# Final FFN layer norm: pre-centred W2 and b2 with a known row mean, and the variance moved from Vector bn_stats to a Scalar square-and-sum

A Trainium2 kernel in raw Bass, reviewed for correctness before it was run.

## The reference

~~~python
import numpy as np
import jax
import jax.numpy as jnp
def _softmax(x, axis=-1):
    return jax.nn.softmax(x, axis=axis)
def _gelu(x):
    return jax.nn.gelu(x, approximate=True)
def _silu(x):
    return jax.nn.silu(x)
def _sigmoid(x):
    return jax.nn.sigmoid(x)
def _layernorm(x, axis=-1, eps=1e-05):
    m = jnp.mean(x, axis=axis, keepdims=True)
    v = jnp.var(x, axis=axis, keepdims=True)
    return (x - m) / jnp.sqrt(v + eps)
def _scatter_add(tgt, idx, src, axis=0):
    return tgt.at[idx].add(src)
def _segment_sum(src, seg, n):
    return jax.ops.segment_sum(src, seg, n)
kernel_name = 'mk_gnn_ffn_d1_gnn_r32_d356f4'
def setup_inputs(seed: int=0):
    np.random.seed(seed)
    _w = jnp.asarray
    def _rec_inputs():
        import jax
        import jax.numpy as jnp
        _gk = jax.random.key(seed)
        x = -0.0002117 + 1 * jax.random.normal(jax.random.fold_in(_gk, 1), (10000, 512), jnp.float32)
        src = jax.random.randint(jax.random.fold_in(_gk, 2), (10000,), 0, 10000, jnp.int32)
        dst = jnp.minimum((10000 * jax.random.uniform(jax.random.fold_in(_gk, 3), (10000,)) ** 2.0).astype(jnp.int32), 9999)
        _o = jnp.argsort(dst, stable=True)
        src = src[_o]
        dst = dst[_o]
        return (x, src, dst)
    x, src, dst = _rec_inputs()
    def _L0_gnn_setup():
        import jax, jax.numpy as jnp
        import numpy as np
        N_NODES = 50000
        N_EDGES = 25000
        D = 512
        N_LAYERS = 3
        EPS = 1e-12
        key = jax.random.key(seed)
        ks = jax.random.split(key, 6)
        x = jax.random.normal(ks[0], (N_NODES, D), dtype=jnp.float32)
        src = jax.random.randint(ks[1], (N_EDGES,), 0, N_NODES, dtype=jnp.int64)
        dst = jax.random.randint(ks[2], (N_EDGES,), 0, N_NODES, dtype=jnp.int64)
        scale = 1.0 / np.sqrt(D)
        W_self = jax.random.normal(ks[3], (N_LAYERS, D, D), dtype=jnp.float32) * scale
        W_neigh = jax.random.normal(ks[4], (N_LAYERS, D, D), dtype=jnp.float32) * scale
        b = jax.random.normal(ks[5], (N_LAYERS, D), dtype=jnp.float32) * 0.01
        return {'x': x, 'src': src, 'dst': dst, 'W_self': W_self, 'W_neigh': W_neigh, 'b': b}
    _L0_gnn_all = _L0_gnn_setup()
    _L0_gnn_in = {k: v for k, v in _L0_gnn_all.items() if k in ('W_self', 'W_neigh', 'b')}
    del _L0_gnn_all
    def _L0_ffn_setup():
        import jax, jax.numpy as jnp
        import numpy as np
        EPS = 1e-05
        TOP_K = 2
        def layer_norm(x, g, b):
            m = x.mean(-1, keepdims=True)
            v = ((x - m) ** 2).mean(-1, keepdims=True)
            return (x - m) / jnp.sqrt(v + EPS) * g + b
        key = jax.random.key(seed)
        ks = jax.random.split(key, 8)
        B, S, D, E, H = (8, 512, 512, 8, 64)
        x = jax.random.normal(ks[0], (B, S, D), dtype=jnp.float32)
        Wg = jax.random.normal(ks[1], (D, E), dtype=jnp.float32) * 0.02
        W1 = jax.random.normal(ks[2], (E, D, H), dtype=jnp.float32) * 0.02
        b1 = jnp.zeros((E, H), dtype=jnp.float32)
        W2 = jax.random.normal(ks[3], (E, H, D), dtype=jnp.float32) * 0.02
        b2 = jnp.zeros((E, D), dtype=jnp.float32)
        ln_g = jnp.ones((D,), dtype=jnp.float32)
        ln_b = jnp.zeros((D,), dtype=jnp.float32)
        out_g = jnp.ones((D,), dtype=jnp.float32)
        out_b = jnp.zeros((D,), dtype=jnp.float32)
        return {'x': x, 'Wg': Wg, 'W1': W1, 'b1': b1, 'W2': W2, 'b2': b2, 'ln_g': ln_g, 'ln_b': ln_b, 'out_g': out_g, 'out_b': out_b}
    _L0_ffn_all = _L0_ffn_setup()
    _L0_ffn_in = {k: v for k, v in _L0_ffn_all.items() if k in ('Wg', 'W1', 'b1', 'W2', 'b2', 'ln_g', 'ln_b', 'out_g', 'out_b')}
    del _L0_ffn_all
    return {'x': x, 'src': src, 'dst': dst, 'L0_gnn_W_self': _L0_gnn_in['W_self'], 'L0_gnn_W_neigh': _L0_gnn_in['W_neigh'], 'L0_gnn_b': _L0_gnn_in['b'], 'L0_ffn_Wg': _L0_ffn_in['Wg'], 'L0_ffn_W1': _L0_ffn_in['W1'], 'L0_ffn_b1': _L0_ffn_in['b1'], 'L0_ffn_W2': _L0_ffn_in['W2'], 'L0_ffn_b2': _L0_ffn_in['b2'], 'L0_ffn_ln_g': _L0_ffn_in['ln_g'], 'L0_ffn_ln_b': _L0_ffn_in['ln_b'], 'L0_ffn_out_g': _L0_ffn_in['out_g'], 'L0_ffn_out_b': _L0_ffn_in['out_b']}
def reference(x, src, dst, L0_gnn_W_self, L0_gnn_W_neigh, L0_gnn_b, L0_ffn_Wg, L0_ffn_W1, L0_ffn_b1, L0_ffn_W2, L0_ffn_b2, L0_ffn_ln_g, L0_ffn_ln_b, L0_ffn_out_g, L0_ffn_out_b):
    import jax
    import jax.numpy as jnp
    def _L0_gnn_ref(x, src, dst, W_self, W_neigh, b):
        import jax, jax.numpy as jnp
        import numpy as np
        N_NODES = 50000
        N_EDGES = 25000
        D = 512
        N_LAYERS = 3
        EPS = 1e-12
        n = x.shape[0]
        deg = jax.ops.segment_sum(jnp.ones_like(dst, dtype=x.dtype), dst, num_segments=n)
        deg = jnp.maximum(deg, 1.0)[:, None]
        h = x
        for l in range(N_LAYERS):
            h_neigh = jax.ops.segment_sum(h[src], dst, num_segments=n) / deg
            rst = h @ W_self[l] + h_neigh @ W_neigh[l] + b[l]
            rst = jax.nn.relu(rst)
            nrm = jnp.sqrt(jnp.sum(rst * rst, axis=-1, keepdims=True))
            h = rst / jnp.maximum(nrm, EPS)
        return h
    def _L0_ffn_ref(x, Wg, W1, b1, W2, b2, ln_g, ln_b, out_g, out_b):
        import jax, jax.numpy as jnp
        import numpy as np
        EPS = 1e-05
        TOP_K = 2
        def layer_norm(x, g, b):
            m = x.mean(-1, keepdims=True)
            v = ((x - m) ** 2).mean(-1, keepdims=True)
            return (x - m) / jnp.sqrt(v + EPS) * g + b
        xn = layer_norm(x, ln_g, ln_b)
        logits = jnp.einsum('bsd,de->bse', xn, Wg)
        probs = jax.nn.softmax(logits, axis=-1)
        top_p, top_i = jax.lax.top_k(probs, TOP_K)
        conf = top_p / top_p.sum(-1, keepdims=True)
        h = jax.nn.gelu(jnp.einsum('bsd,edh->bseh', xn, W1) + b1)
        o = jnp.einsum('bseh,ehd->bsed', h, W2) + b2
        sel = jnp.take_along_axis(o, top_i[..., None], axis=2)
        combined = jnp.einsum('bskd,bsk->bsd', sel, conf)
        return layer_norm(x + combined, out_g, out_b)
    x = x + _L0_gnn_ref(_layernorm(x, axis=-1), src, dst, L0_gnn_W_self, L0_gnn_W_neigh, L0_gnn_b)
    x = x + _L0_ffn_ref(_layernorm(x, axis=-1)[None], L0_ffn_Wg, L0_ffn_W1, L0_ffn_b1, L0_ffn_W2, L0_ffn_b2, L0_ffn_ln_g, L0_ffn_ln_b, L0_ffn_out_g, L0_ffn_out_b)[0]
    return x
_drawn_inputs = setup_inputs
def setup_inputs(seed=0):
    import zlib
    import numpy as np
    out = dict(_drawn_inputs(seed))
    spreads = {'L0_ffn_b1': (0.0, 0.8),
     'L0_ffn_b2': (0.0, 0.1),
     'L0_ffn_ln_g': (1.0, 0.6),
     'L0_ffn_ln_b': (0.0, 0.607),
     'L0_ffn_out_g': (1.0, 0.2),
     'L0_ffn_out_b': (0.0, 0.1)}
    factors = {'L0_gnn_b': 4.567, 'L0_ffn_W1': 3.699, 'L0_ffn_W2': 3.44}
    for name, (base, spread) in spreads.items():
        noise = np.random.default_rng([zlib.crc32(name.encode()), seed]).standard_normal(out[name].shape)
        drawn = base * np.exp(spread * noise) if base else spread * noise
        out[name] = jnp.asarray(drawn.astype(out[name].dtype))
    for name, factor in factors.items():
        out[name] = (out[name] * factor).astype(out[name].dtype)
    return out
~~~

## The kernel before

This version passed the check below.

Parts that the change does not touch are left out, as marked.

~~~python
from contextlib import ExitStack
import concourse.bass as bass
from concourse import mybir
ALU = mybir.AluOpType
ACT = mybir.ActivationFunctionType
AX = mybir.AxisListType
F32 = mybir.dt.float32
F16 = mybir.dt.float16
BF16 = mybir.dt.bfloat16
I32 = mybir.dt.int32
U32 = mybir.dt.uint32
P = 128
N = 10000
E = 10000
D = 512
KC = D // P
LAYERS = 3
EXPERTS = 8
HIDDEN = 64
EPT = P - 1
T = -(-E // EPT)
TN = -(-N // P)
NLAST = N - (TN - 1) * P
NP_, NF = 80, N // 80
SLOTS = T * P
N_FIRST = 2
STEP_GATE = 26
STEP_EDGES = 4
STEP_INFO = STEP_EDGES + 20
STEP_SLOTS = 28
STEP_SCATTER = 48
SLOTS_A_STEP = 3
SCATTER_STEPS = -(-80 // SLOTS_A_STEP)
STEP_TABLES = 78
NODES_A_STEP = 7
X_RING = 4
def WSTEP(m):
    return 2 + 4 * (m - N_FIRST) + (m == 6)
LATE = (0, 6, 16)
LATE_AHEAD = 3
GRING = 4
BIG = float(1 << 20)
LN_EPS = 1e-5
CARRY = 2.0 ** 14
WUP = 2.0 ** 12
LN_UP = 2.0 ** 10
H_UP = 2.0 ** 14
FF_UP = 2.0 ** 5
CONF_UP = 2.0 ** 6
W2_MOST = 2.0 ** 18
GROUP = 4
HT_RING = 12
HD_RING = 4
X2_RING = 16
GEL_RING = 8
Y_LN, Y_H = 2.0 ** 8, 2.0 ** 13
ROOT_2D = 32.0
class Tile:
# ... lines 59 to 70 left out
    @property
    def group(self):
        return self.t // GROUP
    @property
    def place(self):
        return self.t % GROUP
    @property
# ... lines 78 to 82 left out
def run_steps(tiles, stages, begin, end, run=0):
    for step in range(begin, end):
        for off, f in stages:
            if 0 <= step + off < tiles:
                f(Tile(step + off, run))
def run_tiles(tiles, stages, run=0):
    offs = [o for o, _ in stages]
    run_steps(tiles, stages, -max(max(offs), 0), tiles - min(min(offs), 0), run)
def run_plan(tiles, stages, jobs, windows=(), run=0):
    offs = [o for o, _ in stages]
    begin, end = -max(max(offs), 0), max([tiles - min(min(offs), 0)] + [j[0] + 1 for j in jobs])
# ... lines 94 to 175 left out
class FfnSems:
    def __init__(self, sem):
# ... lines 178 to 196 left out
        self.wt = sem("f3_wt")
        self.wtt = sem("f3_wtt")
        self.up = sem("f3_up")
        self.gel = sem("f3_gel")
        self.spread = sem("f3_spread")
        self.hs = sem("f3_hs")
        self.fhi = sem("f3_fhi")
        self.flo = sem("f3_flo")
        self.down = sem("f3_down")
        self.bnz = sem("f3_bnz")
        self.aggz = sem("f3_aggz")
        self.zv = sem("f3_zv")
        self.zr = sem("f3_zr")
        self.o1 = sem("f3_o1")
        self.prior = [sem(f"f3_prior{i}") for i in range(2)]
        self.o = sem("f3_o")
def build(nc, x, src, dst, W_self, W_neigh, b, Wg, W1, b1, W2, b2, ln_g, ln_b, out_g, out_b, out):
    with ExitStack() as ctx:
        def sb(name, shape, dt=F32):
            return ctx.enter_context(nc.sbuf_tensor(name, shape, dt))
        def ps(name, shape, dt=F32):
            return ctx.enter_context(nc.psum_tensor(name, shape, dt))
        def sem(name):
            return ctx.enter_context(nc.semaphore(name))
        def dram(name, shape, dt):
            return nc.dram_tensor(name, shape, dt)
# ... lines 223 to 227 left out
        NAMES = ["n0", "s0", "n1", "s1", "n2", "s2", "w1", "w2"]
        WT = {n: sb(f"w_{n}", [P, 2, KC, D], F16) for n in NAMES}
# ... lines 230 to 281 left out
        G = [sb(f"G{i}", [P, 2 * D], F16) for i in range(2)]
        G += [area[:, 22 * D + D * i:23 * D + D * i].bitcast(F16) for i in range(GRING - 2)]
        Sl = [sb(f"Sl{i}", [P, D]) for i in range(2)]
        X = [sb(f"X{i}", [P, D]) for i in range(2)]
        R = [sb(f"R{i}", [P, D]) for i in range(2)]
        RR = [sb(f"RR{i}", [P, D]) for i in range(2)]
        junk = sb("junk", [P, D])
        HH = [sb(f"HH{i}", [P, 2, D], F16) for i in range(2)]
        HT = [sb(f"HT{i}", [P, 2, KC, P], F16) for i in range(2)]
        YB = [sb(f"YB{i}", [P, 2 * D], F16) for i in range(2)]
        SB = [sb(f"SB{i}", [P, D]) for i in range(2)]
# ... lines 293 to 310 left out
        s_scale = sem("s_scale")
        s_whi = sem("s_whi")
        s_wlo = sem("s_wlo")
        s_bload = sem("s_bload")
        s_dv = sem("s_dv")
        s_pl = sem("s_pl")
        s_bm = sem("s_bm")
        s_ffb = sem("s_ffb")
        s_wgain = sem("s_wgain")
        s_epad = sem("s_epad")
        s_eload = sem("s_eload")
        s_tab = sem("s_tab")
        s_tabp = sem("s_tabp")
        s_infoz = sem("s_infoz")
        s_sc = [sem(f"s_scat{i}") for i in range(2)]
        s_nload = sem("s_nload")
        s_tload = sem("s_tload")
        s_tinit = sem("s_tinit")
        s_scat_in = sem("s_scat_in")
# ... lines 330 to 351 left out
        NB = 0
# ... lines 353 to 364 left out
        M_OF = {"n0": (W_neigh, 0), "s0": (W_self, 0), "n1": (W_neigh, 1), "s1": (W_self, 1),
                "n2": (W_neigh, 2), "s2": (W_self, 2)}
        C = {n: i for i, n in enumerate(NAMES)}
        CG, CB = 8, 9
        FINAL = 10
# ... lines 370 to 374 left out
        XR = [area[:, 16 * D + D * i:16 * D + D * (i + 1)] for i in range(X_RING)]
# ... lines 376 to 378 left out
        XN = ring(16 * D, 2)
        GEL = ring(18 * D, 2)
        Z = ring(20 * D, 2)
        old = {n: WT[n].rearrange("p a c n -> p (a c n)").bitcast(F32) for n in ("n2", "s1", "s2")}
        OUT = [old["s2"][:, D * i:D * (i + 1)] for i in range(2)]
        FH = [old["s2"][:, D * (2 + i):D * (3 + i)].bitcast(F16).rearrange("p (a n) -> p a n", a=2) for i in range(2)]
        HS = [old["s1"][:, D * i:D * (i + 1)] for i in range(2)]
        GEL += [old["s1"][:, D * i:D * (i + 1)] for i in (2, 3)] + [old["n2"][:, D * i:D * (i + 1)] for i in range(4)]
        HTR = []
# ... lines 388 to 392 left out
        HTD = HTR[0:HD_RING]
# ... lines 394 to 399 left out
        HT_LATE = [as_turned(area[:, 8 * D + D * i:8 * D + D * (i + 1)]) for i in range(LATE[1])]
        HT_LAST = [as_turned(X2[X2_RING - LATE[2] + i]) for i in range(LATE[2])]
# ... lines 402 to 426 left out
        thb = lt(2 * GROUP).rearrange("p (i t) -> p i t", i=2)
        hotb = lt(4 * GROUP * EXPERTS).rearrange("p (i t k e) -> p i t k e", i=2, t=GROUP, k=2)
        prb = lt(2 * GROUP).rearrange("p (t k) -> p t k", k=2)
        phb = lt(GROUP, F16).rearrange("p (t k) -> p t k", k=2)
        plb = lt(2 * GROUP).rearrange("p (t k) -> p t k", k=2)
        W128 = lt(GROUP * P, F16).rearrange("p (i t n) -> p i t n", i=2, t=GROUP)
        WTT = [lt(P // 2, F16) for i in range(4)]
        zr = sb("zr", [P, 2])
        zv = sb("zv", [P, 2])
        zm = sb("zm", [P, 2, 2])
        st6b = sb("st6b", [P, 6])
        psA3 = [psA[0][:, :], psT[0].rearrange("p a c n -> p (a c n)").bitcast(F32)]
        psWT = psT[1].rearrange("p a c n -> p (a c n)")
        psG = psA[1]
        psH = psY[0]
        psW = psY[1]
        psO = psS
        def products(eng, acc, lhs, w, stop=True, chunks=range(KC)):
            for c in chunks:
                for n, (a, bpart) in enumerate(((0, 0), (0, 1), (1, 0))):
# ... lines 447 to 450 left out
        def _(sp):
            def load_weight(m):
# ... lines 453 to 457 left out
                if name == "w1":
                    for c in range(KC):
                        sp.dma_start(to[:, c, :].rearrange("p (e h) -> p e h", e=EXPERTS),
                                     W1[:, c * P:(c + 1) * P, :].rearrange("e p h -> p e h")).then_inc(s_wload[m % 2], 16)
                elif name == "w2":
                    w2f = W2.rearrange("e h d -> (e h) d")
                    for c in range(KC):
                        sp.dma_start(to[:, c, :], w2f[c * P:(c + 1) * P, :]).then_inc(s_wload[m % 2], 16)
                else:
                    w, l = M_OF[name]
                    for c in range(KC):
                        sp.dma_start(to[:, c, :], w[l, c * P:(c + 1) * P, :]).then_inc(s_wload[m % 2], 16)
            def small_loads():
                sp.dma_start(bcol[:, :], ln_b.rearrange("(c p) -> p c", p=P)).then_inc(s_bload, 16)
                sp.dma_start(gcol[:, :], ln_g.rearrange("(c p) -> p c", p=P)).then_inc(s_bload, 16)
                for l in range(LAYERS):
                    sp.dma_start(bias[:, l, :], b[l, :].partition_broadcast(P)).then_inc(s_bload, 16)
                sp.dma_start(b1b[:, :], b1.rearrange("e h -> (e h)").partition_broadcast(P)).then_inc(s_bload, 16)
                sp.dma_start(ogb[:, :], out_g.partition_broadcast(P)).then_inc(s_bload, 16)
                sp.dma_start(obb[:, :], out_b.partition_broadcast(P)).then_inc(s_bload, 16)
                sp.dma_start(wgr[:, :, :], Wg.rearrange("(c p) e -> p c e", p=P)).then_inc(s_bload, 16)
                for i in range(6):
                    sp.dma_start(b2r[EXPERTS * i:EXPERTS * (i + 1), :], b2[:, :]).then_inc(s_bload, 16)
            load_weight(0)
            sp.wait_ge(s_epad, 3)
# ... lines 483 to 489 left out
            def load_x(t):
                after(sp, s.rr, (t + (1 - X_RING)).n)
                rows = P if not (t.t == TN - 1) else NLAST
                i = t.slot(X_RING)
                sp.dma_start(XR[i][0:rows, :], x[bass.ds(t.t * P, rows), :]).then_inc(s.x[i], 16)
            def table_starts():
                sp.wait_ge(s_infoz, 2)
# ... lines 497 to 569 left out
        def _(pool):
# ... lines 571 to 645 left out
            for l in (1, 2, 3):
# ... lines 647 to 651 left out
                def gather(t, s=s, l=l):
                    i = t.slot(GRING)
                    after(pool, s.agg, (t + (1 - GRING)).n)
                    pool.indirect_dma_start(G[i][:, :], None, Yd[l - 1][:, :],
                                            bass.IndirectOffsetOnAxis(ap=srcT[:, t.t:t.t + 1], axis=0),
                                            bounds_check=node_limit, oob_is_err=False).then_inc(s.g[i], 16)
                def by_node(t, s=s, l=l):
                    i = t.slot(2)
                    own = t.own
# ... lines 661 to 689 left out
            s = ph[3]
            def pow_of_group(t):
                t = t.own
                if not t.ends_group:
# ... lines 694 to 699 left out
                pool.tensor_tensor(pwb[:, i, 0:k, :], vvb[:, i, 0:k, :], powers[:, 0:k, :], ALU.pow).then_inc(f3.pw, 1)
            def norm3(t):
                i = t.slot(2)
                o = t.own
                pool.wait_ge(s.ss, (t + 1).n)
                after(pool, f3.x2, (o + -1).n)
                pool.tensor_tensor(scl[:, i:i + 1], ssm[:, i:i + 1], halfpow[:, 1:2], ALU.pow).then_inc(s.sc, 1)
            def zr_of(t):
                t = t.own
                i = t.slot(2)
                pool.wait_ge(f3.zv, (t + 1).n)
                after(pool, f3.o, (t + -1).n)
                pool.tensor_tensor(zr[:, i:i + 1], zv[:, i:i + 1], halfpow[:, 1:2], ALU.pow).then_inc(f3.zr, 1)
            def put_out(t):
                t = t.own
                i = t.slot(2)
                pool.wait_ge(f3.o, (t + 1).n)
                if t.t == 0:
                    for k in range(2):
                        pool.wait_ge(f3.prior[k], 16 * ((TN + 1 - k) // 2))
                pool.indirect_dma_start(out[:, :], bass.IndirectOffsetOnAxis(ap=poutT[:, t.t:t.t + 1], axis=0),
                                        OUT[i], None, bounds_check=node_limit, oob_is_err=False, compute_op=ALU.add
                                        ).then_inc(f3.out[i], 16)
            run_tiles(T, [(7, gather), (5, by_node), (4, norm3), (3, pow_of_group), (-10, zr_of),
                          (-11, put_out)], 2)
            for i in range(2):
                pool.wait_ge(f3.out[i], 16 * ((T + 1 - i) // 2))
        @block.scalar
        def _(act):
            act.wait_ge(s_const, 1)
            act.activation(junk[:, 0:P], ones[:, :], ACT.Square).then_inc(s_warm, 1)
            act.wait_ge(s_warm, 1)
            def squares(m):
                name = NAMES[m]
                act.wait_ge(s_wload[m % 2], 64 * (m // 2 + 1))
                if name == "w1":
                    act.wait_ge(s_wgain, 1)
                after(act, s_cn, m)
                act.activation(sqw, raw[:, m % 2, :, :], ACT.Square).then_inc(s_sq, 1)
                if name == "w2":
                    act.wait_ge(s_bload, 16 * 15)
                    act.activation(sqb2[:, :], b2r[0:EXPERTS, :], ACT.Square).then_inc(s_sqb, 1)
            def weight_hi(m):
                act.wait_ge(s_scale, m + 1)
                act.activation(WT[NAMES[m]][:, 0, :, :], raw[:, m % 2, :, :], ACT.Copy, scale=ups[:, m:m + 1]
                               ).then_inc(s_whi, 1)
            def gate_squares():
# ... lines 747 to 753 left out
            def hi0(t):
                i = t.slot(2)
                act.wait_ge(s.rr, (t + 1).n)
                after(act, s.tr, (t + -1).n)
                act.activation(HH[i][:, 0, :], R[i][:, :], ACT.Copy, scale=LN_UP).then_inc(s.hhi, 1)
            def yhi(t, l):
                i = t.slot(2)
# ... lines 761 to 764 left out
                k = Y_LN / (WUP * LN_UP) if l == 0 else Y_H / (WUP * H_UP)
                act.activation(YB[i][:, 0:D], psY[i][:, :], ACT.Copy, scale=k).then_inc(s.yhi, 1)
            def turn0(t):
                i = t.slot(2)
# ... lines 769 to 794 left out
            def hhi(t, l):
# ... lines 796 to 801 left out
                elif t.n >= 2:
                    act.wait_ge(s.tr, turned_by_pe(t + -2 if t.t >= 2 else Tile(T - 2 + t.t, t.run - 1), l))
                act.activation(HH[i][:, 0, :], RR[i][:, :], ACT.Copy, scale=scl[:, i:i + 1]).then_inc(s.hhi, 1)
            def turn_late(t, l):
                if late_place(t, l) is None:
# ... lines 807 to 813 left out
            def sum_squares3(t):
                i = t.slot(2)
                act.wait_ge(ph[3].rr, (t + 1).n)
                after(act, ph[3].ss, (t + -1).n)
                act.activation(junk[:, :], RR[i][:, :], ACT.Square, accum_out=ss[:, i:i + 1]).then_inc(ph[3].dv2, 1)
            def x2_deviations(t):
                t = t.own
                i, j = t.group % 2, t.place
                act.wait_ge(f3.x2, (t + 1).n)
                after(act, f3.lnv, t.group - 1)
                act.activation(bmat.rearrange("p c n -> p (c n)"), X2[t.slot(X2_RING)], ACT.Square, bias=sumx[:, i, j:j + 1],
                               scale=-float(D), accum_out=ssx[:, i, j:j + 1]).then_inc(f3.dev, 1)
            def xn(t):
                t = t.own
                i, g = t.slot(2), t.group % 2
                act.wait_ge(f3.nb, t.group + 1)
                after(act, f3.xlo, (t + -1).n)
                act.activation(XN[i], X2[t.slot(X2_RING)], ACT.Identity, bias=nbb[:, g, t.place:t.place + 1],
                               scale=pwb[:, g, t.place, 0:1]).then_inc(f3.xn, 1)
            def xhi(t):
                t = t.own
                i = t.slot(2)
                act.wait_ge(f3.xn, (t + 1).n)
                if t.t >= 2:
                    act.wait_ge(f3.ht[(t + -2).slot(HT_RING)], (t + -2).landed(HT_RING))
                act.activation(HH[i][:, 0, :], XN[i], ACT.Copy).then_inc(f3.xhi, 1)
            def z_eps(t):
                t = t.own
                i = t.slot(2)
                act.wait_ge(f3.aggz, (t + 1).n)
                after(act, f3.zr, (t + -1).n)
                act.activation(zv[:, i:i + 1], zm[:, i, 1:2], ACT.Identity, bias=ezb[:, t.group % 4, t.place:t.place + 1]
                               ).then_inc(f3.zv, 1)
            def gate_tanh(t):
                t = t.own
                if not t.ends_group:
                    return
                g, k = t.group, t.place + 1
                act.wait_ge(f3.gap, g + 1)
                after(act, f3.w48, g - 1)
                act.activation(thb[:, g % 2, 0:k], gapb[:, g % 2, 0:k], ACT.Tanh, scale=downs[:, CG:CG + 1]
                               ).then_inc(f3.th, 1)
            def weights_in(t):
                t = t.own
                i = t.slot(4)
                act.wait_ge(f3.wt, (t + 1).n)
                after(act, f3.down, (t + -3).n)
                act.activation(WTT[i][:, :], psWT[:, 0:P], ACT.Copy).then_inc(f3.wtt, 1)
            def gelu(t):
                t = t.own
                i = t.slot(GEL_RING)
                act.wait_ge(f3.up, (t + 1).n)
                after(act, f3.hs, (t + (1 - GEL_RING)).n)
                c = C["w1"]
                act.activation(GEL[i], psH[:, :], ACT.Gelu_apprx_tanh, scale=downs[:, c:c + 1]).then_inc(f3.gel, 1)
            def fhi(t):
                t = t.own
                i = t.slot(2)
                act.wait_ge(f3.hs, (t + 1).n)
                after(act, f3.down, (t + -1).n)
                act.activation(FH[i][:, 0, :], HS[i], ACT.Copy).then_inc(f3.fhi, 1)
            run_tiles(T, [(4, lambda t: carry_hi(t, 3)), (-9, fhi), (4, lambda t: relu(t, 3)), (4, sum_squares3), (-8,
                          weights_in), (3, x2_deviations), (-1, xn), (-1, xhi), (-10, z_eps), (-4, gate_tanh), (-4, gelu)], 2)
        @block.vector
        def _(dve):
            n = [0]
            def link(ins):
                n[0] += 1
                ins.then_inc(s_dv, 1)
                dve.wait_ge(s_dv, n[0])
            dve.memset(eDi, -1).then_inc(s_epad, 1)
            dve.memset(eNi, -1).then_inc(s_epad, 1)
# ... lines 886 to 929 left out
            def edges():
# ... lines 931 to 937 left out
                link(dve.memset(eDST[:, 0:1], 0.0))
                dve.tensor_scalar(eDST[:, :], eDST[:, :], BIG, None, ALU.add).then_inc(s_tab, 1)
            def edges_turned():
                dve.wait_ge(s_tabp, 3)
# ... lines 942 to 948 left out
            def bias_columns():
                dve.wait_ge(s_bload, 16 * 15)
                link(dve.tensor_tensor(bcol[:, :], bcol[:, :], gcol[:, :], ALU.subtract))
                for c in range(KC):
                    link(dve.tensor_scalar(bmat[:, c, :], ones[:, :], bcol[:, c:c + 1], None, ALU.mult))
                dve.tensor_scalar(small[:, 0:1], ones[:, 0:1], 1.0, None, ALU.mult).then_inc(s_bm, 1)
            def weight_norm(m):
                dve.wait_ge(s_cn, m + 1)
# ... lines 957 to 960 left out
            def weight_lo(m):
# ... lines 962 to 964 left out
                dve.scalar_tensor_tensor(parts[:, 1, :, :].rearrange("p c n -> p (c n)"),
                                         raw[:, m % 2, :, :].rearrange("p c n -> p (c n)"), ups[:, m:m + 1],
                                         parts[:, 0, :, :].rearrange("p c n -> p (c n)"),
                                         ALU.mult, ALU.subtract).then_inc(s_wlo, 1)
            def gain():
                m = C["w1"]
                w = raw[:, m % 2, :, :]
                dve.wait_ge(s_wload[m % 2], 64 * (m // 2 + 1))
                dve.wait_ge(s_ffb, 2)
                link(dve.tensor_tensor(b1b[:, :], psA[1][:, :], b1b[:, :], ALU.add))
                link(dve.tensor_scalar(b1b[:, :], b1b[:, :], 1.0 / D, None, ALU.mult))
                link(dve.tensor_scalar(bgb[:, :], psA[0][:, 0:EXPERTS], 1.0 / D, None, ALU.mult))
                for c in range(KC):
                    link(dve.scalar_tensor_tensor(w[:, c, :], w[:, c, :], gcol[:, c:c + 1], b1b[:, :], ALU.mult, ALU.add))
                dve.tensor_scalar(small[:, 0:1], ones[:, 0:1], 1.0, None, ALU.mult).then_inc(s_wgain, 1)
            def gate_gain():
                for c in range(KC):
                    link(dve.scalar_tensor_tensor(wgs[:, c, :], wgr[:, c, :], gcol[:, c:c + 1], bgb[:, :],
                                                  ALU.mult, ALU.add))
                dve.tensor_scalar(small[:, 0:1], ones[:, 0:1], 1.0, None, ALU.mult).then_inc(s_wgain, 1)
            def gate_norm():
                dve.wait_ge(s_cn, 9)
                link(dve.tensor_reduce(cmax[:, CG:CG + 1], psA[0][:, 0:EXPERTS], AX.X, ALU.max))
                dve.tensor_scalar(cmax[:, CG:CG + 1], cmax[:, CG:CG + 1], 1e-30, None, ALU.max).then_inc(s_cmax, 1)
            def gate_parts():
# ... lines 990 to 996 left out
                link(dve.tensor_scalar(expo[:, :], small[:, 3:4].bitcast(U32), 0x7F800000, None, ALU.bitwise_and))
                link(dve.tensor_scalar(downs[:, CB:CB + 1], expo[:, :].bitcast(F32), 0.5 / FF_UP, None, ALU.mult))
                link(dve.tensor_scalar(ups[:, CB:CB + 1].bitcast(U32), expo[:, :], 0x7F800000, None, ALU.bitwise_xor))
                link(dve.tensor_scalar(ups[:, CB:CB + 1], ups[:, CB:CB + 1], FF_UP, None, ALU.mult))
            def last_scales():
                c1, c2 = C["w1"], C["w2"]
                at = slice(FINAL, FINAL + 1)
                link(dve.tensor_scalar(downs[:, CB:CB + 1], ups[:, CB:CB + 1], 1.0 / CONF_UP, None, ALU.mult))
                link(dve.tensor_scalar(small[:, 7:8], ups[:, CB:CB + 1], ups[:, c2:c2 + 1], None, ALU.mult))
                link(dve.tensor_scalar(iden_up[:, :], iden[:, :], small[:, 7:8], 1.0 / LN_UP, ALU.mult, ALU.mult))
                link(dve.tensor_scalar(ups[:, at], small[:, 7:8], 1.0 / CONF_UP, None, ALU.mult))
                link(dve.tensor_scalar(downs[:, at], small[:, 7:8], small[:, 7:8], 4.0 * LN_EPS / CONF_UP ** 2,
                                       ALU.mult, ALU.mult))
                for c, part in ((CG, 0.5), (c1, 1.0)):
                    link(dve.tensor_scalar(downs[:, c:c + 1], downs[:, c:c + 1], part / LN_UP, None, ALU.mult))
                for name in ("s1", "s2"):
                    c = C[name]
                    link(dve.tensor_scalar(downs[:, c:c + 1], downs[:, c:c + 1], 1.0 / H_UP, None, ALU.mult))
            def bias2_parts():
# ... lines 1016 to 1041 left out
            def stats0(t):
                i = t.slot(X_RING)
                dve.wait_ge(s.x[i], t.landed(X_RING))
                after(dve, s.dv, t.t)
                dve.bn_stats(st6[:, :], XR[i]).then_inc(s.r, 1)
                dve.wait_ge(s.r, (t + 1).n)
                after(dve, s.rr, (t + (1 - X_RING)).n)
                dve.bn_aggr(mv[:, i, :], st6[:, :]).then_inc(s.dv, 1)
                dve.wait_ge(s.dv, (t + 1).n)
                after(dve, s.sc, (t + (1 - X_RING)).n)
                dve.tensor_scalar(ssm[:, i:i + 1], mv[:, i, 1:2], LN_EPS, None, ALU.add).then_inc(s.ss, 1)
            def norm0(t):
                i, q = t.slot(2), t.slot(X_RING)
# ... lines 1055 to 1095 left out
            def unplaced_nodes():
# ... lines 1097 to 1101 left out
                link(dve.tensor_tensor_scan(nCZ, ones[0:NP_, 0:NF], nZ, 0.0, ALU.mult, ALU.add))
                dve.tensor_copy(small[0:NP_, 5:6], nCZ[:, NF - 1:NF]).then_inc(s_tab, 1)
            def node_ranks():
                dve.wait_ge(s_tabp, 4)
# ... lines 1106 to 1110 left out
            def free_slots(t):
                at = (t + -STEP_SLOTS).t * NODES_A_STEP
                for k in range(at, min(at + NODES_A_STEP, NF)):
                    c = k - at
                    dve.scalar_tensor_tensor(junk[0:NP_, c * T:(c + 1) * T] if c < 6 else free_junk, Fj, nR[:, k:k + 1], S1,
                                             ALU.is_le, ALU.mult, accum_out=nSL[:, k:k + 1]).then_inc(s_free, 1)
            def slots_by_node():
                dve.wait_ge(s_free, NF)
# ... lines 1119 to 1131 left out
            def tables():
# ... lines 1133 to 1138 left out
                for l in range(LAYERS):
                    c = C[f"n{l}"]
                    link(dve.tensor_scalar(invs[:, l, :], invdeg[:, :], downs[:, c:c + 1],
                                           WUP / (Y_LN if l == 0 else Y_H), ALU.mult, ALU.mult))
                dve.tensor_scalar(small[:, 0:1], ones[:, 0:1], 1.0, None, ALU.mult).then_inc(s_tables, 1)
            def tables_at_last(t):
                if t.t == STEP_TABLES:
                    tables()
            FREE_STEPS = -(-NF // NODES_A_STEP)
            rest = range(N_FIRST, len(NAMES))
            run_plan(TN,
                     [(-1, lambda t: sev_early(t, 0)), (2, norm0), (4, stats0), (2, lo0), (0, tables_at_last),
                      (0, lambda t: ylo(t, 0))],
                     [(-3, weight_norm, 1), (-2, weight_scale, 1), (-2, weight_lo, 0), (0, weight_lo, 1),
                      (0, self_down, None), (1, bias_columns, None), (1, edges, None), (3, edges_turned, None)]
                     + [(WSTEP(m) + 2, weight_norm, m) for m in rest] + [(WSTEP(m) + 3, weight_scale, m) for m in rest]
                     + [(WSTEP(m) + 5, weight_lo, m) for m in rest]
                     + [(WSTEP(C["w1"]) - 1, gain, None), (WSTEP(C["w1"]), gate_gain, None),
                        (STEP_GATE + 2, gate_norm, None),
                        (STEP_GATE + 3, gate_parts, None),
                        (STEP_GATE + 7, last_scales, None),
                        (STEP_GATE + 9, bias2_parts, None),
                        (STEP_SLOTS - 2, unplaced_nodes, None),
                        (STEP_SLOTS, node_ranks, None), (STEP_SLOTS + FREE_STEPS, slots_by_node, None),
                        (STEP_SCATTER - 1, slots_turned, None), (STEP_TABLES, slot_table_loaded, None)],
                     [(STEP_SLOTS, STEP_SLOTS + FREE_STEPS, free_slots)])
            def one_hot(t, l):
                dve.tensor_scalar(members(t), iota16[:, :], colT[:, t.t:t.t + 1],
                                  rowval[:, 1:2] if t.t == 0 else rowval[:, 0:1],
                                  ALU.is_equal, ALU.mult).then_inc(ph[l].smat, 1)
            def carry_lo(t, l):
                s = ph[l]
                i, o = t.slot(2), (t + 1).slot(GRING)
# ... lines 1172 to 1174 left out
                dve.scalar_tensor_tensor(G[o][0:1, D:2 * D], (psA3 if l == 3 else psA)[i][0:1, :], 1.0 / CARRY,
                                         G[o][0:1, 0:D], ALU.mult, ALU.subtract).then_inc(s.clo, 1)
            def combine(t, l):
                s = ph[l]
                i = t.slot(2)
# ... lines 1180 to 1185 left out
                dve.scalar_tensor_tensor(R[i][:, :], (psA3 if l == 3 else psA)[i][:, :], invs[:, l - 1, t.t:t.t + 1],
                                         Sl[i][:, :], ALU.mult, ALU.add).then_inc(s.r, 1)
            def sum_squares(t, l):
                s = ph[l]
                i = t.slot(2)
                dve.wait_ge(s.r, (t + 1).n)
                dve.scalar_tensor_tensor(junk[:, :], R[i][:, :], 0.0, R[i][:, :], ALU.max, ALU.mult,
                                         accum_out=ss[:, i:i + 1]).then_inc(s.dv2, 1)
            def sum_floor(t, l):
                s = ph[l]
# ... lines 1196 to 1200 left out
            def hlo(t, l):
# ... lines 1202 to 1204 left out
                dve.scalar_tensor_tensor(HH[i][:, 1, :], RR[i][:, :], scl[:, i:i + 1], HH[i][:, 0, :],
                                         ALU.mult, ALU.subtract).then_inc(s.hlo, 1)
            for l in (1, 2):
                def sev_late(k, l=l):
# ... lines 1209 to 1272 left out
            def logits(t):
                t = t.own
                dve.wait_ge(f3.gate, (t + 1).n)
                dve.tensor_reduce(lgb[:, t.group % 2, t.place, :], psG[:, 0:2 * EXPERTS].rearrange("p (a e) -> p e a", a=2),
                                  AX.X, ALU.add).then_inc(f3.logit, 1)
            def largest(t):
                t = t.own
                i, j = t.group % 2, t.place
                dve.wait_ge(f3.logit, (t + 1).n)
                dve.max(gvb[:, i, j, :], lgb[:, i, j, :]).then_inc(f3.top, 1)
            def largest_index(t):
                t = t.own
                i, j = t.group % 2, t.place
                dve.wait_ge(f3.top, (t + 1).n)
                dve.max_index(gib[:, i, j, :], gvb[:, i, j, :], lgb[:, i, j, :]).then_inc(f3.topi, 1)
            def gaps(t):
                t = t.own
                if not t.ends_group:
# ... lines 1291 to 1294 left out
                after(dve, f3.th, g - 1)
                dve.tensor_tensor(gapb[:, i, 0:k], gvb[:, i, 0:k, 0], gvb[:, i, 0:k, 1], ALU.subtract).then_inc(f3.gap, 1)
            def hots(t):
                t = t.own
                if not t.ends_group:
# ... lines 1300 to 1303 left out
                dve.tensor_tensor(hotb[:, i, 0:k, :, :],
                                  iota_row[:, 0:EXPERTS].unsqueeze(1).unsqueeze(1).to_broadcast([P, k, 2, EXPERTS]),
                                  gib[:, i, 0:k, 0:2].unsqueeze(3).to_broadcast([P, k, 2, EXPERTS]), ALU.is_equal
                                  ).then_inc(f3.hot, 1)
            def confidences(t):
                t = t.own
                if not t.ends_group:
# ... lines 1311 to 1325 left out
                w.then_inc(f3.w48, 1)
            def hs(t):
                t = t.own
                i = t.slot(2)
                dve.wait_ge(f3.gel, (t + 1).n)
                dve.wait_ge(f3.spread, (t + 1).n)
                dve.scalar_tensor_tensor(HS[i], GEL[t.slot(GEL_RING)], downs[:, CB:CB + 1], psW[:, :], ALU.mult, ALU.mult
                                         ).then_inc(f3.hs, 1)
            def flo(t):
                t = t.own
                i = t.slot(2)
                dve.wait_ge(f3.fhi, (t + 1).n)
                dve.tensor_tensor(FH[i][:, 1, :], HS[i], FH[i][:, 0, :], ALU.subtract).then_inc(f3.flo, 1)
            def z_stats(t):
                t = t.own
                dve.wait_ge(f3.down, (t + 1).n)
                dve.bn_stats(st6b[:, :], psO[t.slot(2)][:, :]).then_inc(f3.bnz, 1)
            def z_mean_var(t):
                t = t.own
                dve.wait_ge(f3.bnz, (t + 1).n)
                after(dve, f3.zv, (t + -1).n)
                dve.bn_aggr(zm[:, t.slot(2), :], st6b[:, :]).then_inc(f3.aggz, 1)
            def z_gain(t):
                t = t.own
                i = t.slot(2)
                dve.wait_ge(f3.aggz, (t + 1).n)
                dve.scalar_tensor_tensor(Z[i], psO[i][:, :], zm[:, i, 0:1], ogb[:, :], ALU.subtract, ALU.mult
                                         ).then_inc(f3.o1, 1)
            def result(t):
                t = t.own
                i = t.slot(2)
                dve.wait_ge(f3.o1, (t + 1).n)
                dve.wait_ge(f3.zr, (t + 1).n)
                if t.t >= 2:
                    dve.wait_ge(f3.out[i], (t + -2).landed(2))
                dve.scalar_tensor_tensor(OUT[i], Z[i], zr[:, i:i + 1], X2[t.slot(X2_RING)], ALU.mult, ALU.add
                                         ).then_inc(f3.o, 1)
            def sev_last(k):
                sev(late_tile(k, 2), 2)
            run_plan(T, [(-9, hs), (-5, confidences), (4, lambda t: carry_lo(t, 3)), (4, lambda t: combine(t, 3)), (3,
                          x2), (-4, logits), (-9, flo), (4, norm_floor), (2, group_scales), (-4, largest), (-4, largest_index), (-4, gaps), (3, group_vars), (-10, z_stats), (-4, hots),
                          (-10, z_mean_var), (-11, result), (-10, z_gain), (-1, xlo)],
                     [(max(k - LATE_AHEAD, -1) - 3, sev_last, k) for k in range(LATE[2])], run=2)
        @block.tensor
        def _(pe):
            pe.wait_ge(s_const, 1)
            pe.wait_ge(s_constv, 1)
            def tp(o, i, rows):
                return pe.transpose(o, i, iden[0:rows, 0:rows])
            def bias_products():
                m = C["w1"]
                pe.wait_ge(s_bm, 1)
                pe.wait_ge(s_wload[m % 2], 64 * (m // 2 + 1))
                for c in range(KC):
                    mm = pe.matmul(psA[1][:, :], bmat[:, c, :], raw[:, m % 2, c, :], start=(c == 0), stop=(c == KC - 1))
# ... lines 1381 to 1515 left out
            def turn_w(t):
                t = t.own
                pe.wait_ge(f3.w48, t.group + 1)
                after(pe, f3.wtt, t.t)
                pe.wait_ge(f3.pad, 1)
                pe.transpose(psWT[:, 0:P], W128[:, t.group % 2, t.place, :], iden16[:, :]).then_inc(f3.wt, 1)
            def up(t):
                t = t.own
# ... lines 1524 to 1541 left out
                                   start=True, stop=True)
                mm.then_inc(f3.spread, 1)
            def down(t):
                t = t.own
                i = t.slot(2)
                h = HTR[t.slot(HT_RING)]
                pe.wait_ge(f3.fhi, (t + 1).n)
                pe.wait_ge(f3.flo, (t + 1).n)
                after(pe, f3.o1, (t + -1).n)
                products(pe, psO[i][:, :], FH[i].rearrange("p a (c n) -> p a c n", c=KC), WT["w2"], stop=False)
                for a in range(2):
                    for c in range(KC):
                        pe.matmul(psO[i][:, c * P:(c + 1) * P], h[:, a, c, :], iden_up[:, :], start=False, stop=False)
                pe.matmul(psO[i][:, :], WTT[t.slot(4)][:, :], b2s[:, :], start=False, stop=True).then_inc(f3.down, 1)
            def own_last(t):
                k = t.t + LATE_AHEAD
                if k < LATE[2]:
                    own_late(k, 2)
            s = ph[3]
# ... lines 1561 to 1563 left out
_INS = ['x', 'src', 'dst', 'L0_gnn_W_self', 'L0_gnn_W_neigh', 'L0_gnn_b', 'L0_ffn_Wg', 'L0_ffn_W1', 'L0_ffn_b1',
        'L0_ffn_W2', 'L0_ffn_b2', 'L0_ffn_ln_g', 'L0_ffn_ln_b', 'L0_ffn_out_g', 'L0_ffn_out_b']
_OUTS = [((N, D), 'float32')]
def kernel(**inputs):
# ... lines 1568 to 1573 left out
    for name in _INS:
        a = _np.ascontiguousarray(inputs[name])
        arrays[f"in_{name}_dram"] = a
        args.append(nc.dram_tensor(f"in_{name}_dram", a.shape, _mybir.dt.from_np(a.dtype), kind="ExternalInput").ap())
    for i, (shape, dtype) in enumerate(_OUTS):
        dt = _mybir.dt.from_np(_np.dtype(dtype))
        args.append(nc.dram_tensor(f"out_{i}_dram", shape, dt, kind="ExternalOutput").ap())
# ... lines 1581 to 1584 left out
~~~

## The change

The last layer norm no longer measures the mean of each output row. W2's rows and b2 are centred over the output dimension during setup, and the residual carries a known offset of one unit, so every row of `psO` has mean `small[:, 7:8]`. ScalarE then gets the variance in one `Square` activation with an accumulator, VectorE adds the scaled epsilon, and `z_gain` subtracts the constant as soon as `down` is done. This removes `bn_stats` and `bn_aggr` from the busy Vector queue, and the schedule of the last weight moves to make room for the centring.

~~~diff
--- before.py
+++ after.py
@@ -34,9 +34,9 @@
 STEP_TABLES = 78
 NODES_A_STEP = 7
 X_RING = 4
 def WSTEP(m):
-    return 2 + 4 * (m - N_FIRST) + (m == 6)
+    return 2 + 4 * (m - N_FIRST) + (m >= 6) + (m == 7)
 LATE = (0, 6, 16)
 LATE_AHEAD = 3
 GRING = 4
 BIG = float(1 << 20)
@@ -202,10 +202,9 @@
         self.hs = sem("f3_hs")
         self.fhi = sem("f3_fhi")
         self.flo = sem("f3_flo")
         self.down = sem("f3_down")
-        self.bnz = sem("f3_bnz")
-        self.aggz = sem("f3_aggz")
+        self.zq = sem("f3_zq")
         self.zv = sem("f3_zv")
         self.zr = sem("f3_zr")
         self.o1 = sem("f3_o1")
         self.prior = [sem(f"f3_prior{i}") for i in range(2)]
@@ -316,8 +315,9 @@
         s_pl = sem("s_pl")
         s_bm = sem("s_bm")
         s_ffb = sem("s_ffb")
         s_wgain = sem("s_wgain")
+        s_wcent = sem("s_wcent")
         s_epad = sem("s_epad")
         s_eload = sem("s_eload")
         s_tab = sem("s_tab")
         s_tabp = sem("s_tabp")
@@ -432,10 +432,10 @@
         W128 = lt(GROUP * P, F16).rearrange("p (i t n) -> p i t n", i=2, t=GROUP)
         WTT = [lt(P // 2, F16) for i in range(4)]
         zr = sb("zr", [P, 2])
         zv = sb("zv", [P, 2])
-        zm = sb("zm", [P, 2, 2])
-        st6b = sb("st6b", [P, 6])
+        zq = sb("zq", [P, 2])
+        zshift = sb("zshift", [P, 1])
         psA3 = [psA[0][:, :], psT[0].rearrange("p a c n -> p (a c n)").bitcast(F32)]
         psWT = psT[1].rearrange("p a c n -> p (a c n)")
         psG = psA[1]
         psH = psY[0]
@@ -719,10 +719,9 @@
                         pool.wait_ge(f3.prior[k], 16 * ((TN + 1 - k) // 2))
                 pool.indirect_dma_start(out[:, :], bass.IndirectOffsetOnAxis(ap=poutT[:, t.t:t.t + 1], axis=0),
                                         OUT[i], None, bounds_check=node_limit, oob_is_err=False, compute_op=ALU.add
                                         ).then_inc(f3.out[i], 16)
-            run_tiles(T, [(7, gather), (5, by_node), (4, norm3), (3, pow_of_group), (-10, zr_of),
-                          (-11, put_out)], 2)
+            run_tiles(T, [(7, gather), (-11, zr_of), (5, by_node), (4, norm3), (3, pow_of_group), (-11, put_out)], 2)
             for i in range(2):
                 pool.wait_ge(f3.out[i], 16 * ((T + 1 - i) // 2))
         @block.scalar
         def _(act):
@@ -733,8 +732,10 @@
                 name = NAMES[m]
                 act.wait_ge(s_wload[m % 2], 64 * (m // 2 + 1))
                 if name == "w1":
                     act.wait_ge(s_wgain, 1)
+                if name == "w2":
+                    act.wait_ge(s_wcent, 2)
                 after(act, s_cn, m)
                 act.activation(sqw, raw[:, m % 2, :, :], ACT.Square).then_inc(s_sq, 1)
                 if name == "w2":
                     act.wait_ge(s_bload, 16 * 15)
@@ -836,15 +837,15 @@
                 act.wait_ge(f3.xn, (t + 1).n)
                 if t.t >= 2:
                     act.wait_ge(f3.ht[(t + -2).slot(HT_RING)], (t + -2).landed(HT_RING))
                 act.activation(HH[i][:, 0, :], XN[i], ACT.Copy).then_inc(f3.xhi, 1)
-            def z_eps(t):
-                t = t.own
-                i = t.slot(2)
-                act.wait_ge(f3.aggz, (t + 1).n)
-                after(act, f3.zr, (t + -1).n)
-                act.activation(zv[:, i:i + 1], zm[:, i, 1:2], ACT.Identity, bias=ezb[:, t.group % 4, t.place:t.place + 1]
-                               ).then_inc(f3.zv, 1)
+            def z_squares(t):
+                t = t.own
+                i = t.slot(2)
+                act.wait_ge(f3.down, (t + 1).n)
+                after(act, f3.zv, (t + -1).n)
+                act.activation(junk[:, :], psO[i][:, :], ACT.Square, bias=zshift[:, 0:1], scale=D ** -0.5,
+                               accum_out=zq[:, i:i + 1]).then_inc(f3.zq, 1)
             def gate_tanh(t):
                 t = t.own
                 if not t.ends_group:
                     return
@@ -872,9 +873,9 @@
                 act.wait_ge(f3.hs, (t + 1).n)
                 after(act, f3.down, (t + -1).n)
                 act.activation(FH[i][:, 0, :], HS[i], ACT.Copy).then_inc(f3.fhi, 1)
             run_tiles(T, [(4, lambda t: carry_hi(t, 3)), (-9, fhi), (4, lambda t: relu(t, 3)), (4, sum_squares3), (-8,
-                          weights_in), (3, x2_deviations), (-1, xn), (-1, xhi), (-10, z_eps), (-4, gate_tanh), (-4, gelu)], 2)
+                          weights_in), (3, x2_deviations), (-1, xn), (-1, xhi), (-10, z_squares), (-4, gate_tanh), (-4, gelu)], 2)
         @block.vector
         def _(dve):
             n = [0]
             def link(ins):
@@ -976,8 +977,24 @@
                 link(dve.tensor_scalar(bgb[:, :], psA[0][:, 0:EXPERTS], 1.0 / D, None, ALU.mult))
                 for c in range(KC):
                     link(dve.scalar_tensor_tensor(w[:, c, :], w[:, c, :], gcol[:, c:c + 1], b1b[:, :], ALU.mult, ALU.add))
                 dve.tensor_scalar(small[:, 0:1], ones[:, 0:1], 1.0, None, ALU.mult).then_inc(s_wgain, 1)
+            def center_bias2():
+                rows = 6 * EXPERTS
+                dve.wait_ge(s_bload, 16 * 15)
+                link(dve.tensor_reduce(small[0:rows, 12:13], b2r[:, :], AX.X, ALU.add))
+                link(dve.tensor_scalar(small[0:rows, 12:13], small[0:rows, 12:13], -1.0 / D, None, ALU.mult))
+                dve.tensor_scalar(b2r[:, :], b2r[:, :], small[0:rows, 12:13], None, ALU.add).then_inc(s_wcent, 1)
+            def row_means():
+                m = C["w2"]
+                dve.wait_ge(s_wload[m % 2], 64 * (m // 2 + 1))
+                link(dve.tensor_reduce(small[:, 8:12], raw[:, m % 2, :, :], AX.X, ALU.add))
+                link(dve.tensor_scalar(small[:, 8:12], small[:, 8:12], -1.0 / D, None, ALU.mult))
+            def center_rows():
+                w = raw[:, C["w2"] % 2, :, :]
+                for c in range(KC):
+                    k = dve.tensor_scalar(w[:, c, :], w[:, c, :], small[:, 8 + c:9 + c], None, ALU.add)
+                k.then_inc(s_wcent, 1)
             def gate_gain():
                 for c in range(KC):
                     link(dve.scalar_tensor_tensor(wgs[:, c, :], wgr[:, c, :], gcol[:, c:c + 1], bgb[:, :],
                                                   ALU.mult, ALU.add))
@@ -1002,8 +1019,9 @@
                 c1, c2 = C["w1"], C["w2"]
                 at = slice(FINAL, FINAL + 1)
                 link(dve.tensor_scalar(downs[:, CB:CB + 1], ups[:, CB:CB + 1], 1.0 / CONF_UP, None, ALU.mult))
                 link(dve.tensor_scalar(small[:, 7:8], ups[:, CB:CB + 1], ups[:, c2:c2 + 1], None, ALU.mult))
+                link(dve.tensor_scalar(zshift[:, :], small[:, 7:8], -(D ** -0.5), None, ALU.mult))
                 link(dve.tensor_scalar(iden_up[:, :], iden[:, :], small[:, 7:8], 1.0 / LN_UP, ALU.mult, ALU.mult))
                 link(dve.tensor_scalar(ups[:, at], small[:, 7:8], 1.0 / CONF_UP, None, ALU.mult))
                 link(dve.tensor_scalar(downs[:, at], small[:, 7:8], small[:, 7:8], 4.0 * LN_EPS / CONF_UP ** 2,
                                        ALU.mult, ALU.mult))
@@ -1153,8 +1171,10 @@
                       (0, self_down, None), (1, bias_columns, None), (1, edges, None), (3, edges_turned, None)]
                      + [(WSTEP(m) + 2, weight_norm, m) for m in rest] + [(WSTEP(m) + 3, weight_scale, m) for m in rest]
                      + [(WSTEP(m) + 5, weight_lo, m) for m in rest]
                      + [(WSTEP(C["w1"]) - 1, gain, None), (WSTEP(C["w1"]), gate_gain, None),
+                        (WSTEP(C["w2"]) - 3, center_bias2, None), (WSTEP(C["w2"]) - 2, row_means, None),
+                        (WSTEP(C["w2"]) - 1, center_rows, None),
                         (STEP_GATE + 2, gate_norm, None),
                         (STEP_GATE + 3, gate_parts, None),
                         (STEP_GATE + 7, last_scales, None),
                         (STEP_GATE + 9, bias2_parts, None),
@@ -1335,22 +1355,20 @@
                 t = t.own
                 i = t.slot(2)
                 dve.wait_ge(f3.fhi, (t + 1).n)
                 dve.tensor_tensor(FH[i][:, 1, :], HS[i], FH[i][:, 0, :], ALU.subtract).then_inc(f3.flo, 1)
-            def z_stats(t):
-                t = t.own
+            def z_var(t):
+                t = t.own
+                i = t.slot(2)
+                dve.wait_ge(f3.zq, (t + 1).n)
+                after(dve, f3.zr, (t + -1).n)
+                dve.tensor_tensor(zv[:, i:i + 1], zq[:, i:i + 1], ezb[:, t.group % 4, t.place:t.place + 1], ALU.add
+                                  ).then_inc(f3.zv, 1)
+            def z_gain(t):
+                t = t.own
+                i = t.slot(2)
                 dve.wait_ge(f3.down, (t + 1).n)
-                dve.bn_stats(st6b[:, :], psO[t.slot(2)][:, :]).then_inc(f3.bnz, 1)
-            def z_mean_var(t):
-                t = t.own
-                dve.wait_ge(f3.bnz, (t + 1).n)
-                after(dve, f3.zv, (t + -1).n)
-                dve.bn_aggr(zm[:, t.slot(2), :], st6b[:, :]).then_inc(f3.aggz, 1)
-            def z_gain(t):
-                t = t.own
-                i = t.slot(2)
-                dve.wait_ge(f3.aggz, (t + 1).n)
-                dve.scalar_tensor_tensor(Z[i], psO[i][:, :], zm[:, i, 0:1], ogb[:, :], ALU.subtract, ALU.mult
+                dve.scalar_tensor_tensor(Z[i], psO[i][:, :], small[:, 7:8], ogb[:, :], ALU.subtract, ALU.mult
                                          ).then_inc(f3.o1, 1)
             def result(t):
                 t = t.own
                 i = t.slot(2)
@@ -1361,11 +1379,11 @@
                 dve.scalar_tensor_tensor(OUT[i], Z[i], zr[:, i:i + 1], X2[t.slot(X2_RING)], ALU.mult, ALU.add
                                          ).then_inc(f3.o, 1)
             def sev_last(k):
                 sev(late_tile(k, 2), 2)
-            run_plan(T, [(-9, hs), (-5, confidences), (4, lambda t: carry_lo(t, 3)), (4, lambda t: combine(t, 3)), (3,
-                          x2), (-4, logits), (-9, flo), (4, norm_floor), (2, group_scales), (-4, largest), (-4, largest_index), (-4, gaps), (3, group_vars), (-10, z_stats), (-4, hots),
-                          (-10, z_mean_var), (-11, result), (-10, z_gain), (-1, xlo)],
+            run_plan(T, [(-9, hs), (-11, z_var), (-5, confidences), (4, lambda t: carry_lo(t, 3)), (4, lambda t: combine(t, 3)), (3,
+                          x2), (-4, logits), (-9, flo), (4, norm_floor), (2, group_scales), (-4, largest), (-4, largest_index), (-4, gaps), (3, group_vars), (-4, hots),
+                          (-11, result), (-10, z_gain), (-1, xlo)],
                      [(max(k - LATE_AHEAD, -1) - 3, sev_last, k) for k in range(LATE[2])], run=2)
         @block.tensor
         def _(pe):
             pe.wait_ge(s_const, 1)
@@ -1547,8 +1565,9 @@
                 h = HTR[t.slot(HT_RING)]
                 pe.wait_ge(f3.fhi, (t + 1).n)
                 pe.wait_ge(f3.flo, (t + 1).n)
                 after(pe, f3.o1, (t + -1).n)
+                after(pe, f3.zq, (t + -1).n)
                 products(pe, psO[i][:, :], FH[i].rearrange("p a (c n) -> p a c n", c=KC), WT["w2"], stop=False)
                 for a in range(2):
                     for c in range(KC):
                         pe.matmul(psO[i][:, c * P:(c + 1) * P], h[:, a, c, :], iden_up[:, :], start=False, stop=False)
~~~

## The check

The check is the build for the chip, then a run in the instruction-level simulator with its race detector on. The run must end, and the outputs must be finite and agree with the reference within bounds. The ways it can end:

A. it passes
B. a data race: two accesses to the same memory (SBUF, PSUM or DRAM) that nothing orders, a PSUM bank conflict among them
C. a semaphore race: a wait that different increments can meet, or an increment or clear that is not ordered with a wait and can change what the wait sees
D. deadlock or hang: instructions wait on each other for ever, whether the build finds the cycle, the simulator stops, or the run times out
E. NaN or inf turns up in an output or on the way
F. wrong values: finite, but they differ from the reference by more than the check allows
G. a read of memory that was never written or still holds another tile's data, or an access out of bounds
H. the build refuses the kernel: no space, an operand or instruction that the hardware rules do not allow, or a check of the builder such as low-precision accumulation
I. the chip stops the program with an error

## The review, before the run

**Numerics.** A constant added to a whole row does not change a layer norm, so centring W2's rows and b2 is legal. `bias_columns` forms ln_b − ln_g and `gain` adds b1b/D to every row. Both imply that the turned activations are xn+1 with row mean 1. `iden_up` scales them by `small[:, 7:8]/LN_UP`, so the mean of `psO` is `small[:, 7:8]`. `Square(psO·D^-0.5 − small7·D^-0.5)` summed over 512 columns is the population variance that `bn_aggr` gave. Safe.

**Centring.** `s_wcent` gets 1 from `center_bias2` and 1 from the last chunk of `center_rows`, both on Vector, and `squares("w2")` waits for 2. `row_means` waits for 64·4 on `s_wload[1]`, which is loads 1, 3, 5 and 7. b2r's wait of 16·15 matches the fifteen small loads. Only the last of four independent writes increments, which relies on in-order completion within Vector. Columns 8–12 of `small` need at least 13 columns, and its declaration is not shown.

**Schedule.** WSTEP(7) goes from 22 to 24. Centring runs at steps 21–23, norm at 26, scale at 27, lo at 29. Gate norm stays at 28 and `last_scales` at 33, so the order of norms and scales is kept. `row_means` needs the w2 load one step earlier, relative to WSTEP, than `gain` needs w1. The SP plan is hidden, so a small deadlock risk remains.

**Small rings.**
- `zq[i]`: `after(act, f3.zv, (t + -1).n)` protects the read of tile t−2.
- `zv[i]`: `after(dve, f3.zr, …)` does the same.
- `zr[i]`: `f3.o` covers it.
- `Z[i]`: `result(t-1)` waits for `o1(t-1)`, which Vector issues after `result(t-2)`.
- Pool's earlier `zr_of` waits for `z_var` of the same step, which needs only the previous Scalar step. No cycle found.

**psO.** PE's reuse waits for `o1` and `zq` up to t−2, so write-after-read is safe. The two readers are not ordered with each other: `z_squares` (Scalar) and `z_gain` (Vector) both wait only for `f3.down`, then read the same `psO[i]` bank on all partitions. Before, only Vector read it. The Trainium skill's PSUM page counts ScalarE-read against VectorE-read on one bank and quadrant as a collision. Visible older code avoids this: `hs` and `gelu` use different banks, and `ylo` needs `yhi`'s output first. If the detector includes read pairs, this is a bank conflict.

**junk.** `z_squares` writes its discarded output to the single `junk[:, :]`, as `sum_squares3` does. While `xn` and `xhi` run (steps 1 to T), `xhi`'s wait on Scalar's own `f3.xn` separates one `z_squares` from the next. With T = 79 those stages stop after step 79, but `z_squares` runs until step 88.

At step 88 Scalar has only `z_squares(78)`. It waits for `down(78)` and for `zv` ≥ 77, which means tiles up to 76. `down(78)` waits for `zq` ≥ 77, tiles up to 76 again, and for `fhi(78)`, which Scalar issued before `z_squares(77)`. No wait covers `z_squares(77)`, so its 512-column write to `junk` is ordered with the next one by program order alone.

The older code avoids exactly this. `free_slots` gives its seven outputs separate slices plus `free_junk`, and `x2_deviations` discards into `bmat` rather than `junk`.

**Least trusted place:** `z_squares`, both for its PSUM read unordered with `z_gain` and for the shared `junk` in the drain. Waiting for `f3.zq` in `z_gain` would order the two reads. The `junk` writes need their own cure: alternating scratch buffers, or a wait for the previous tile's `zq`.

Chances: A 34%, B 46%, C 1%, D 6%, E 1%, F 5%, G 3%, H 3%, I 1%.

Forecast: B.

## The result

The version failed with a data race.

~~~text
PsumBankConflict: PSUM bank conflict (core 0): Activation READ(psS0) and the earlier DVE READ(psS0) both use PSUM bank 6, partitions 0-31, and nothing orders them: the earlier instruction is DVE instruction #2236 and engine Activation is only synchronized with DVE instructions through #2230. Two engines may not access one 2048-byte PSUM bank within the same 32-partition quadrant at the same time, reads included and whether or not their bytes overlap (here partitions 0-127 on DVE and 0-127 on Activation): the bank is one single-ported RAM per partition and the hardware does not arbitrate. On trn2 the NEFF runs to completion and NRT reports TRAINIUM_NC_ERROR_TYPE_PSUM_COLLISION (NRT_EXEC_COMPLETED_WITH_ERR, code 1004), a colliding read can return corrupted data and a colliding Activation or DVE write is mostly dropped; measured for every pairing of a PE write, an Activation read or write and a DVE read or write in one block, clean across quadrants and across banks. Order the two with a semaphore wait, or put them on different banks. (neuron-cc's scheduler fences such pairs, in a pass concourse does not run; Tile serializes the accesses to each PSUM bank.)
Prior Instruction I-15908 : DVE TensorScalarPtr wait:S[f3_down]>=1 out=[dt.float32@area_set+10240:[[12288, 128], [1, 512]]] in=[dt.float32@psS0_set:[[512, 128], [1, 512]], dt.float32@small_set+7:[[16, 128], [1, 1]], dt.float32@ogb_set:[[512, 128], [1, 512]]] op0=AluOpType.subtract reverse0=False op1=AluOpType.mult reverse1=False apply_transpose=False is_tensor_scalar_addr=False is_scalar_tensor_tensor=True is_tensor_tensor_scan=False negate_second_output=False  update:S[f3_o1]++1
Current Instruction I-8196 : ACT Activation wait:S[f3_down]>=1 out=[dt.float32@junk_set:[[512, 128], [1, 512]], dt.float32@zq_set:[[2, 128], [1, 1]]] in=[dt.float32@psS0_set:[[512, 128], [1, 512]], dt.float32@zshift_set:[[1, 128], [1, 1]], 0.04419417382415922, 0] func=ActivationFunctionType.Square  update:S[f3_zq]++1
~~~

## The repair

A later version passed the same check. Against the failing version:

~~~diff
--- before.py
+++ after.py
@@ -835,19 +835,19 @@
                 t = t.own
                 i = t.slot(2)
                 act.wait_ge(f3.xn, (t + 1).n)
                 if t.t >= 2:
                     act.wait_ge(f3.ht[(t + -2).slot(HT_RING)], (t + -2).landed(HT_RING))
                 act.activation(HH[i][:, 0, :], XN[i], ACT.Copy).then_inc(f3.xhi, 1)
             def z_squares(t):
                 t = t.own
                 i = t.slot(2)
-                act.wait_ge(f3.down, (t + 1).n)
+                act.wait_ge(f3.o1, (t + 1).n)
                 after(act, f3.zv, (t + -1).n)
                 act.activation(junk[:, :], psO[i][:, :], ACT.Square, bias=zshift[:, 0:1], scale=D ** -0.5,
                                accum_out=zq[:, i:i + 1]).then_inc(f3.zq, 1)
             def gate_tanh(t):
                 t = t.own
                 if not t.ends_group:
                     return
                 g, k = t.group, t.place + 1
                 act.wait_ge(f3.gap, g + 1)
@@ -1559,19 +1559,18 @@
                     mm = pe.matmul(psW[:, m * P:(m + 1) * P], spread[:, m * P:(m + 1) * P], WTT[t.slot(4)][:, :],
                                    start=True, stop=True)
                 mm.then_inc(f3.spread, 1)
             def down(t):
                 t = t.own
                 i = t.slot(2)
                 h = HTR[t.slot(HT_RING)]
                 pe.wait_ge(f3.fhi, (t + 1).n)
                 pe.wait_ge(f3.flo, (t + 1).n)
-                after(pe, f3.o1, (t + -1).n)
                 after(pe, f3.zq, (t + -1).n)
                 products(pe, psO[i][:, :], FH[i].rearrange("p a (c n) -> p a c n", c=KC), WT["w2"], stop=False)
                 for a in range(2):
                     for c in range(KC):
                         pe.matmul(psO[i][:, c * P:(c + 1) * P], h[:, a, c, :], iden_up[:, :], start=False, stop=False)
                 pe.matmul(psO[i][:, :], WTT[t.slot(4)][:, :], b2s[:, :], start=False, stop=True).then_inc(f3.down, 1)
             def own_last(t):
                 k = t.t + LATE_AHEAD
                 if k < LATE[2]:
~~~

## Which parts matter

Each of these was run through the same check:

- only the part of the repair at lines 844 to 844 (from `act.wait_ge(f3.down, (t + 1).n)`) of the failing version: passed the check
- only the part of the repair at lines 1568 to 1568 (from `after(pe, f3.o1, (t + -1).n)`) of the failing version: failed with a data race, as before

## Why

The fault is that two engines read the same PSUM tile with nothing ordering them. In `z_squares`, ScalarE runs `act.wait_ge(f3.down, (t + 1).n)` and then squares all of `psO[i][:, :]`. In `z_gain`, VectorE runs `dve.wait_ge(f3.down, (t + 1).n)` and then reads the same `psO[i][:, :]`.

Both waits are met by the same increment, the one on the last matmul of `down`. From then on both engines may stream the bank. `after(act, f3.zv, (t + -1).n)` only covers `zv` increments of earlier tiles, so it says nothing about this tile's `z_gain`.

The message fits this pair line by line. The prior instruction is a DVE `TensorScalarPtr` that waits for `S[f3_down]>=1`, reads `psS0` with `small` and `ogb`, and updates `f3_o1`, so it is `z_gain`. The current one is an `Activation` that waits for `S[f3_down]>=1`, reads `psS0`, writes `junk` and `zq`, and updates `f3_zq`, so it is `z_squares`. A count of 1 is the first `down`, hence tile 0, slot 0. ScalarE is synchronized with VectorE only through #2230, and the read is #2236.

The version before had a single engine reading `psO` after `down`: `z_stats` and `z_gain` were both on VectorE, and ScalarE's `z_eps` read `zm` in SBUF. Moving the variance to ScalarE added the second PSUM reader. The change did protect the write side with `after(pe, f3.zq, (t + -1).n)`, but it ordered neither reader after the other.

The repair at line 844 makes `z_squares` wait for `f3.o1`. `z_gain` increments `o1` on completion, and it had waited for `down`. So the new wait implies both that the data is there and that VectorE's read is over. Run alone, this line passed. It removes the overlap itself, so it is a cure.

The removal of `after(pe, f3.o1, (t + -1).n)` has no part in the cure. Run alone, it failed as before. It is a tidy-up: with line 844 `zq` of a tile implies its `o1`, so of the two waits `down` needs only the `zq` wait. Without line 844, `zq` does not imply `o1`.

The evidence leaves one thing open: whether `z_squares`' writes to the one `junk` buffer in the final steps were a second fault. The check reported only the bank conflict. Line 844 happens to order those writes too. T is 79, so at step 88 VectorE's list puts `z_var(77)` ahead of `z_gain(78)`. `z_var(77)` waits for `zq` ≥ 78, which means `z_squares(77)` is done. `z_squares(78)` now waits for `o1` of `z_gain(78)`. This takes `run_plan`, whose body is not printed in full, to follow list order within a step. The passing run therefore does not show that the old `junk` writes would have been accepted.

## On a chip

Yes, if the two reads overlap in time, and both are released by the same `f3.down` increment. The Trainium skill's PSUM page reports that a ScalarE read against a VectorE read on one bank and quadrant raised `PSUM_COLLISION` on every execute of its campaign, whose streams were made to overlap, and that colliding readers mostly get wrong data, which here would spoil `zq` or `Z`. No chip run of this kernel is shown.

## The review in hindsight

The review was right in letter and in place. The deciding step was listing the readers of `psO` after the change and comparing their waits: "both wait only for `f3.down`, then read the same `psO[i]` bank on all partitions". It also noticed that only VectorE had read the bank before.

One flaw remains. It hedged with "If the detector includes read pairs" and left 34% on a pass, although the page it cited counts read pairs as collisions on the chip.

Its sentence "The `junk` writes need their own cure" stands beside its own suggestion, a wait for `f3.zq` in `z_gain`. In the printed code that wait does not put `z_squares(77)` before `z_squares(78)`, so beside that cure the sentence was no mistake. The repair orders the reads the other way, and the run of line 844 alone passed with `junk` untouched. The new wait reaches back through `z_gain(78)` and `z_var(77)` to `z_squares(77)`, so one wait orders both places. Whether `junk` was a fault in the failing version was not shown, so that suspicion is neither confirmed nor refuted.

Its suggested cure, `z_gain` waiting for `f3.zq`, orders the same two reads in the other direction; not run.

## What to carry to other kernels

When work on a PSUM tile moves from one engine to another, list every engine that now reads that bank and find the wait that puts one after the other. A shared wait on the producer orders each reader after the write and leaves the readers unordered, and two reads of one PSUM bank and quadrant from different engines already conflict if they overlap in time. Making the second reader wait on the first reader's completion semaphore orders the pair, and it can make the producer's separate wait for the first reader redundant.
